# A change to a kernel

A Trainium2 kernel in raw Bass. Each change is traced through the code before it is run; then its result is given, and at the end why.

## The inputs

From the reference program:

~~~python
kernel_name = 'mk_dlrm_tower_d1_rec_r8_2a03e6'
~~~

The reference program's inputs, by name, type and shape:

~~~text
r_dense_features: float32 [2048, 128]
ids: int32 [2048, 26]
tbl_0: float32 [1000, 128]
tbl_1: float32 [1000, 128]
tbl_2: float32 [125000, 128]
tbl_3: float32 [1000, 128]
tbl_4: float32 [12500, 128]
tbl_5: float32 [1250, 128]
tbl_6: float32 [1000, 128]
tbl_7: float32 [12500, 128]
tbl_8: float32 [1000, 128]
tbl_9: float32 [1000, 128]
tbl_10: float32 [1250, 128]
tbl_11: float32 [1250, 128]
tbl_12: float32 [1000, 128]
tbl_13: float32 [1000, 128]
tbl_14: float32 [1250, 128]
tbl_15: float32 [1000, 128]
tbl_16: float32 [1250, 128]
tbl_17: float32 [1000, 128]
tbl_18: float32 [1000, 128]
tbl_19: float32 [1250, 128]
tbl_20: float32 [1250, 128]
tbl_21: float32 [12500, 128]
tbl_22: float32 [1250, 128]
tbl_23: float32 [1000, 128]
tbl_24: float32 [12500, 128]
tbl_25: float32 [1000, 128]
W_top1: float32 [479, 512]
b_top1: float32 [512]
W_top2: float32 [512, 256]
b_top2: float32 [256]
W_top3: float32 [256, 1]
~~~

## The kernel

This version passes the check below.

~~~python
import concourse.bass as bass
from concourse import mybir
from contextlib import ExitStack
NUM_HOT = 13
def dlrm_tower(nc, ids, dense, tables, ident, hot_ids, hot_tables, hot_rows, w1, b1, w2, b2, w3, out):
    fp32 = mybir.dt.float32
    fp32r = mybir.dt.float32r
    i16 = mybir.dt.int16
    i32 = mybir.dt.int32
    ALU = mybir.AluOpType
    ACT = mybir.ActivationFunctionType
    P = 128
    TILES = ids.shape[1]
    TURNS = TILES // 2
    NC = len(tables)
    NH = len(hot_tables)
    NR = NC + 1
    NF = NR + NH
    D = dense.shape[2]
    NJ = NF - 1
    HALF_K = 16
    SB = 2 * P
    HP_ROWS, HC = hot_rows.shape
    SLOTS = 3
    AHEAD = 4
    N1, N2 = w1.shape[1], w2.shape[1]
    C1, C2 = N1 // P, N2 // P
    PIECES, FILL = pair_pieces(NF)
    ZC = len(FILL)
    ZP = max(FILL)
    MOVED = 16 * len(PIECES)
    RELUS = C1 + C2
    GROUPS = [list(range(g, min(g + 4, NR))) for g in range(0, NR, 4)]
    NG = len(GROUPS)
    IDS_A = SLOTS
    HOT = [list(range(f, min(f + 2, NH))) for f in range(0, NH, 2)]
    assert NG == 4 and len(HOT) == 7 and C1 == 4 and C2 == 2
    TILE0 = [("hot", 0), ("hot", 1), ("rows", 0, 0), ("hot", 2), ("rows", 0, 1), ("rows", 0, 2), ("hot", 3),
             ("rows", 0, 3), ("hot", 4), ("hot", 5), ("hot", 6)]
    TILE1 = [("rows", 1, g) for g in range(NG)]
    UNITS = TILE0 + TILE1
    U = len(UNITS)
    BANKS = 3
    assert U % BANKS == 0
    STEPS = (TILE0[:7] + [("round_pairs",)] + TILE0[7:] + [("layer", "1a"), ("gram", 0)] + TILE1[:1]
             + [("layer", "1b")] + TILE1[1:3] + [("dense",)] + TILE1[3:] + [("layer", "2"), ("gram", 1), ("layer", "3")])
    ctx = ExitStack()
    with ctx:
        def sb(name, shape, dt=fp32):
            return ctx.enter_context(nc.sbuf_tensor(name, shape, dt))
        def sem(name):
            return ctx.enter_context(nc.semaphore(name))
        base = nc.sbuf_base
        lows = sb("lows", [P, NH * HC * D + (ZC + 1) * N1])
        hot_raw = lows[:, 0:NH * HC * D].rearrange("p (f c d) -> p f c d", f=NH, c=HC)
        w1_raw = lows[:, NH * HC * D:].rearrange("p (c n) -> p c n", n=N1)
        at = (base + 31) // 32 * 32
        hot_lo = nc.alloc_sbuf_tensor_at("hot_lo", [P, NH, HC, D], fp32r, offset=at)
        w1_lo = nc.alloc_sbuf_tensor_at("w1_lo", [P, ZC + 1, N1], fp32r, offset=at + NH * HC * D * 4)
        idx = sb("idx", [P, TILES, NC], i32)
        rows = sb("rows", [P, NR, D])
        feats = sb("feats", [D, 2, P, NF])
        dense_hi = sb("dense_hi", [D, SB], fp32r)
        dense_lo = sb("dense_lo", [D, SB], fp32r)
        gram = sb("gram", [P, NJ * P])
        pairs = sb("pairs", [P, ZC, SB])
        pairs_lo = pairs[:, :, :].bitcast(fp32r)
        pairs_hi = sb("pairs_hi", [P, ZC, SB], fp32r)
        h1 = sb("h1", [P, C1, SB])
        h2 = h1[:, 0:C2, :]
        ident_sb = sb("ident_sb", [P, P])
        w1_hi = sb("w1_hi", [P, ZC + 1, N1], fp32r)
        w2_sb = sb("w2_sb", [P, C1, N2])
        w3_sb = sb("w3_sb", [P, C2])
        b1_sb = sb("b1_sb", [P, C1])
        b2_sb = sb("b2_sb", [P, C2])
        hot_hi = sb("hot_hi", [P, NH, HC, D], fp32r)
        onehot = [sb(f"onehot{n}", [P, HC, SB], fp32r) for n in range(SLOTS)]
        hot_rows_sb = sb("hot_rows_sb", [P, HC])
        ids_b = sb("ids_b", [P, NH, SB], i16)
        y = gram[64:65, 0:TURNS * SB]
        psum = ctx.enter_context(nc.psum_tensor("psum", [P, 8, 512], fp32))
        FP, ROWS_P, GP, HP = (0, 1, 2), 3, (4, 5), (6, 7)
        LAST = (HP[0], FP[0], HP[1], FP[1])
        idx_in = sem("idx_in")
        dense_in = [sem(f"dense_in{t}") for t in range(2)]
        gathered = [[sem(f"gathered{t}_{g}") for g in range(NG)] for t in range(2)]
        raw_in = [sem(f"raw_in{f}") for f in range(NH)]
        ids_in = [sem(f"ids_in{n}") for n in range(2)]
        hot_rows_in = sem("hot_rows_in")
        ident_in = sem("ident_in")
        weights_in = sem("weights_in")
        raw_w1_in = sem("raw_w1_in")
        w1_rounded = sem("w1_rounded")
        w1_split = sem("w1_split")
        zeroed = sem("zeroed")
        pairs_rounded = sem("pairs_rounded")
        pairs_split = sem("pairs_split")
        dense_rounded = sem("dense_rounded")
        dense_split = sem("dense_split")
        hot_rounded = sem("hot_rounded")
        hot_split = sem("hot_split")
        row_numbers = sem("row_numbers")
        compared = sem("compared")
        hot_done = sem("hot_done")
        rows_done = sem("rows_done")
        feats_out = sem("feats_out")
        gram_done = [sem(f"gram_done{h}") for h in range(2)]
        gram_out = [sem(f"gram_out{h}") for h in range(2)]
        pairs_in = [sem(f"pairs_in{t}") for t in range(2)]
        mlp_a = sem("mlp_a")
        mlp_b = sem("mlp_b")
        relu_out = sem("relu_out")
        y_out = sem("y_out")
        stored = sem("stored")
        block = ctx.enter_context(nc.Block())
        def place(*unit):
            n = UNITS.index(unit)
            return n, FP[n % BANKS]
        def wait_feats(eng, s, *unit):
            eng.wait_ge(feats_out, U * s + place(*unit)[0] + 1)
        def wait_rows(eng, s, t, g):
            eng.wait_ge(rows_done, 2 * NG * s + NG * t + g + 1)
        def wait_rows_free(eng, s, t, g):
            if t == 1:
                wait_rows(eng, s, 0, g)
            elif s > 0:
                wait_rows(eng, s - 1, 1, g)
        def copy_gram(eng, copy, h, s, t, first):
            dst = gram[0:NJ, :].rearrange("i (j q h k) -> i j q h k", j=NJ, q=4, h=2)
            if t == 1:
                eng.wait_ge(pairs_in[0], MOVED * (s + 1))
            elif not first:
                eng.wait_ge(pairs_in[1], MOVED * s)
            eng.wait_ge(gram_done[h], 2 * s + t + 1)
            for q in range(4):
                copy(dst[:, :, q, h, :],
                     psum[32 * q:32 * q + NJ, GP[h], 0:HALF_K * NJ].rearrange(
                         "i (k j) -> i j k", j=NJ)).then_inc(gram_out[h], 1)
        def move_pairs(eng, t, pieces):
            for c, p0, n, j0, w in pieces:
                eng.dma_start(pairs[p0:p0 + n * w, c, t * P:(t + 1) * P],
                              gram[0:n, (j0 - 1) * P:(j0 - 1 + w) * P].rearrange(
                                  "i (j b) -> i j b", j=w)).then_inc(pairs_in[t], 16)
        LAST_HERE = PIECES[0::2]
        LAST_ACT = PIECES[1::2]
        @block.sync
        def _(sp):
            def load_ids(s, part):
                a, b = ((0, IDS_A), (IDS_A, NH))[part]
                if s > 0:
                    sp.wait_ge(compared, NH * (s - 1) + b)
                sp.dma_start(ids_b[:, a:b, :].rearrange("p f b -> p (f b)"),
                             hot_ids[s:s + 1, a * SB:b * SB].to_broadcast([P, (b - a) * SB])).then_inc(
                                 ids_in[part], 16)
            def load_dense(s, t):
                wait_rows_free(sp, s, t, 0)
                sp.dma_start(rows[:, 0, :], dense[2 * s + t, :, :]).then_inc(dense_in[t], 16)
            def wait_gram(s, t):
                if s == 0 and t == 0:
                    sp.wait_ge(zeroed, 1)
                elif t == 0:
                    sp.wait_ge(mlp_b, 2 * s - 1)
                for h in range(2):
                    sp.wait_ge(gram_out[h], 4 * (2 * s + t + 1))
            def load_table(f):
                src = hot_tables[f].rearrange("(p c) d -> p c d", c=HC)
                for a, b in ((0, 112), (112, HP_ROWS)):
                    sp.dma_start(hot_raw[a:b, f, :, :], src[a:b, :, :]).then_inc(raw_in[f], 16)
            sp.dma_start(hot_rows_sb[0:HP_ROWS, :], hot_rows).then_inc(hot_rows_in, 16)
            sp.dma_start(idx[:, :, :], ids).then_inc(idx_in, 16)
            sp.dma_start(ident_sb[:, :], ident).then_inc(ident_in, 16)
            load_ids(0, 0)
            load_table(0)
            load_table(1)
            load_table(2)
            load_dense(0, 0)
            load_table(3)
            load_ids(0, 1)
            for f in range(4, NH):
                load_table(f)
            sp.dma_start(w1_raw, w1.rearrange("(c p) n -> p c n", p=P)).then_inc(raw_w1_in, 16)
            sp.dma_start(w2_sb[:, :, :], w2.rearrange("(c p) n -> p c n", p=P)).then_inc(weights_in, 16)
            sp.dma_start(w3_sb[:, :], w3).then_inc(weights_in, 16)
            sp.dma_start(b1_sb[:, :], b1).then_inc(weights_in, 16)
            sp.dma_start(b2_sb[:, :], b2).then_inc(weights_in, 16)
            for s in range(TURNS):
                load_dense(s, 1)
                if s + 1 < TURNS:
                    load_ids(s + 1, 0)
                wait_gram(s, 0)
                move_pairs(sp, 0, PIECES)
                if s + 1 < TURNS:
                    load_ids(s + 1, 1)
                    load_dense(s + 1, 0)
                wait_gram(s, 1)
                move_pairs(sp, 1, PIECES if s + 1 < TURNS else LAST_HERE)
            sp.wait_ge(y_out, TURNS)
            sp.dma_start(out, y).then_inc(stored, 16)
            sp.wait_ge(stored, 16)
        @block.gpsimd
        def _(pool):
            pool.wait_ge(idx_in, 16)
            for s in range(TURNS):
                for t in range(2):
                    if s > 0 and t == 0:
                        pool.wait_ge(gram_done[1], 2 * s)
                    for g, features in enumerate(GROUPS):
                        wait_rows_free(pool, s, t, g)
                        for f in features:
                            if f > 0:
                                pool.indirect_dma_start(
                                    out=rows[:, f, :], out_offset=None, in_=tables[f - 1],
                                    in_offset=bass.IndirectOffsetOnAxis(ap=idx[:, 2 * s + t, f - 1:f], axis=0),
                                ).then_inc(gathered[t][g], 16)
        @block.vector
        def _(dve):
            def copy(o, x):
                return nc.vector.tensor_copy(o, x)
            def rest(f):
                dve.wait_ge(hot_rounded, f + 1)
                nc.vector.tensor_tensor(hot_lo[0:HP_ROWS, f, :, :].rearrange("p c d -> p (c d)"),
                                        hot_raw[0:HP_ROWS, f, :, :].rearrange("p c d -> p (c d)"),
                                        hot_hi[0:HP_ROWS, f, :, :].rearrange("p c d -> p (c d)").bitcast(fp32),
                                        ALU.subtract).then_inc(hot_split, 1)
            def compare(s, f, first):
                if f == 0 or f == IDS_A:
                    dve.wait_ge(ids_in[f // IDS_A], 16 * (s + 1))
                if f >= SLOTS:
                    dve.wait_ge(hot_done, NH * s + f - SLOTS + 1)
                elif not first:
                    dve.wait_ge(hot_done, NH * (s - 1) + (NH - 1 - (NH - 1 - f) % SLOTS) + 1)
                nc.vector.tensor_tensor(
                    onehot[f % SLOTS][0:HP_ROWS, :, :],
                    ids_b[0:HP_ROWS, f:f + 1, :].to_broadcast([HP_ROWS, HC, SB]),
                    psum[0:HP_ROWS, ROWS_P, 0:HC].rearrange("p (c o) -> p c o", o=1).to_broadcast(
                        [HP_ROWS, HC, SB]),
                    ALU.is_equal).then_inc(compared, 1)
            def rest_of_pairs(s):
                dve.wait_ge(pairs_rounded, s + 1)
                nc.vector.tensor_tensor(pairs_lo[0:ZP, :, :].rearrange("p c b -> p (c b)"),
                                        pairs[0:ZP, :, :].rearrange("p c b -> p (c b)"),
                                        pairs_hi[0:ZP, :, :].rearrange("p c b -> p (c b)").bitcast(fp32),
                                        ALU.subtract).then_inc(pairs_split, 1)
            def rest_of_dense(s):
                dve.wait_ge(dense_rounded, s + 1)
                nc.vector.tensor_tensor(dense_lo[:, :],
                                        feats[:, :, :, 0].rearrange("d t n -> d (t n)"),
                                        dense_hi[:, :].bitcast(fp32),
                                        ALU.subtract).then_inc(dense_split, 1)
            def turn(s, first, last):
                for f in range(SLOTS, NH):
                    compare(s, f, first)
                    if first:
                        rest(f)
                if first:
                    dve.wait_ge(w1_rounded, 1)
                    nc.vector.tensor_tensor(w1_lo[:, :, :].rearrange("p c n -> p (c n)"),
                                            w1_raw.rearrange("p c n -> p (c n)"),
                                            w1_hi[:, :, :].rearrange("p c n -> p (c n)").bitcast(fp32),
                                            ALU.subtract).then_inc(w1_split, 1)
                else:
                    rest_of_pairs(s - 1)
                if not last:
                    compare(s + 1, 0, False)
                copy_gram(dve, copy, 1, s, 0, first)
                if not last:
                    compare(s + 1, 1, False)
                    compare(s + 1, 2, False)
                rest_of_dense(s)
                copy_gram(dve, copy, 1, s, 1, first)
            nc.vector.memset(pairs[:, :, :], 0.0).then_inc(zeroed, 1)
            dve.wait_ge(row_numbers, 1)
            for f in range(SLOTS):
                compare(0, f, True)
                rest(f)
            turn(0, True, False)
            with dve.Fori(1, TURNS - 1) as s:
                turn(s, False, False)
            turn(TURNS - 1, False, True)
            rest_of_pairs(TURNS - 1)
        @block.scalar
        def _(act):
            def copy(o, x):
                return nc.scalar.activation(o, x, ACT.Copy)
            def round_hot(f):
                act.wait_ge(raw_in[f], 32)
                copy(hot_hi[0:HP_ROWS, f, :, :].rearrange("p c d -> p (c d)"),
                     hot_raw[0:HP_ROWS, f, :, :].rearrange("p c d -> p (c d)")).then_inc(hot_rounded, 1)
            def round_w1():
                act.wait_ge(raw_w1_in, 16)
                copy(w1_hi[:, :, :].rearrange("p c n -> p (c n)"),
                     w1_raw.rearrange("p c n -> p (c n)")).then_inc(w1_rounded, 1)
            def round_pairs(s):
                for t in range(2):
                    act.wait_ge(pairs_in[t], MOVED * (s + 1))
                copy(pairs_hi[0:ZP, :, :].rearrange("p c b -> p (c b)"),
                     pairs[0:ZP, :, :].rearrange("p c b -> p (c b)")).then_inc(pairs_rounded, 1)
            def copy_hot(s, u):
                n, bank = place("hot", u)
                a, w = HOT[u][0], len(HOT[u])
                act.wait_ge(hot_done, NH * s + a + w)
                copy(feats[:, :, :, NR + a:NR + a + w].rearrange("d t n f -> d (t n) f"),
                     psum[:, bank, 0:w * SB].rearrange("d (f n) -> d n f", f=w)).then_inc(feats_out, 1)
            def copy_rows(s, t, g, first):
                n, bank = place("rows", t, g)
                w = len(GROUPS[g])
                wait_rows(act, s, t, g)
                if g == 0 and not first:
                    act.wait_ge(dense_split, s)
                copy(feats[:, t, :, 4 * g:4 * g + w],
                     psum[:, bank, 0:w * P].rearrange("d (f n) -> d n f", f=w)).then_inc(feats_out, 1)
            def round_dense(s):
                for t in range(2):
                    wait_feats(act, s, "rows", t, 0)
                copy(dense_hi[:, :], feats[:, :, :, 0].rearrange("d t n -> d (t n)")).then_inc(dense_rounded, 1)
            def relu(dst, bias, bank, chunks):
                for n, c in enumerate(chunks):
                    nc.scalar.activation(dst[:, c, :], psum[:, bank, n * SB:(n + 1) * SB], ACT.Relu,
                                         bias=bias[:, c:c + 1]).then_inc(relu_out, 1)
            def last_layer1(s):
                for c in range(C1):
                    act.wait_ge((mlp_a, mlp_b)[c // 2], 2 * s + 1)
                    nc.scalar.activation(h1[:, c, :], psum[:, LAST[c], 0:SB], ACT.Relu,
                                         bias=b1_sb[:, c:c + 1]).then_inc(relu_out, 1)
            def layer1a(s):
                act.wait_ge(mlp_a, 2 * s + 1)
                relu(h1, b1_sb, HP[0], (0, 1))
            def layer1b(s):
                act.wait_ge(mlp_b, 2 * s + 1)
                relu(h1, b1_sb, HP[1], (2, 3))
            def layer2(s):
                act.wait_ge(mlp_a, 2 * s + 2)
                relu(h2, b2_sb, HP[0], (0, 1))
            def layer3(s):
                act.wait_ge(mlp_b, 2 * s + 2)
                copy(y[:, bass.ds(s * SB, SB)], psum[0:1, HP[1], 0:SB]).then_inc(y_out, 1)
            layers = {"1a": layer1a, "1b": layer1b, "2": layer2, "3": layer3}
            def turn(s, first):
                for kind, *n in STEPS:
                    if kind == "hot":
                        copy_hot(s, *n)
                        if first:
                            for f in (2 * n[0] + AHEAD, 2 * n[0] + AHEAD + 1):
                                if f < NH:
                                    round_hot(f)
                            if n[0] == len(HOT) - 1:
                                round_w1()
                    elif kind == "rows":
                        copy_rows(s, *n, first)
                    elif kind == "gram":
                        copy_gram(act, copy, 0, s, *n, first)
                    elif kind == "dense":
                        round_dense(s)
                    elif kind == "round_pairs" and not first:
                        round_pairs(s - 1)
                    elif kind == "layer" and not first:
                        layers[n[0]](s - 1)
            act.wait_ge(hot_rows_in, 16)
            copy(psum[0:HP_ROWS, ROWS_P, 0:HC], hot_rows_sb[0:HP_ROWS, :]).then_inc(row_numbers, 1)
            for f in range(AHEAD):
                round_hot(f)
            turn(0, True)
            act.wait_ge(weights_in, 16 * 4)
            with act.Fori(1, TURNS) as s:
                turn(s, False)
            for h in range(2):
                act.wait_ge(gram_out[h], 8 * TURNS)
            move_pairs(act, 1, LAST_ACT)
            round_pairs(TURNS - 1)
            last_layer1(TURNS - 1)
            layer2(TURNS - 1)
            layer3(TURNS - 1)
        @block.tensor
        def _(pe):
            def wait_bank(s, n):
                if not (isinstance(s, int) and U * s + n < BANKS):
                    pe.wait_ge(feats_out, U * s + n - BANKS + 1)
            def hot(s, u, first):
                n, bank = place("hot", u)
                wait_bank(s, n)
                for f in HOT[u]:
                    pe.wait_ge(compared, NH * s + f + 1)
                    for part in (hot_hi, hot_lo):
                        if first:
                            pe.wait_ge(hot_rounded if part is hot_hi else hot_split, f + 1)
                        for c in range(HC):
                            mm = nc.tensor.matmul(psum[:, bank, (f % 2) * SB:(f % 2 + 1) * SB],
                                                  part[0:HP_ROWS, f, c, :],
                                                  onehot[f % SLOTS][0:HP_ROWS, c, :],
                                                  start=(part is hot_hi and c == 0),
                                                  stop=(part is hot_lo and c == HC - 1))
                    mm.then_inc(hot_done, 1)
            def transposes(s, t, g):
                n, bank = place("rows", t, g)
                if g == 0:
                    pe.wait_ge(dense_in[t], 16 * (s + 1))
                pe.wait_ge(gathered[t][g], 16 * sum(f > 0 for f in GROUPS[g]) * (s + 1))
                wait_bank(s, n)
                for m, f in enumerate(GROUPS[g]):
                    mm = nc.tensor.transpose(psum[:, bank, m * P:(m + 1) * P], rows[:, f, :], ident_sb[:, :])
                mm.then_inc(rows_done, 1)
            def grams(s, t, first):
                wait_feats(pe, s, *(TILE0, TILE1)[t][-1])
                for h in range(2):
                    if not (first and t == 0):
                        pe.wait_ge(gram_out[h], 4 * (2 * s + t))
                    for k in range(HALF_K):
                        for q in range(4):
                            n = 32 * q + HALF_K * h + k
                            mm = nc.tensor.matmul(psum[32 * q:32 * q + NJ, GP[h], k * NJ:(k + 1) * NJ],
                                                  feats[:, t, n, 0:NJ], feats[:, t, n, 1:NF],
                                                  start=True, stop=True)
                    mm.then_inc(gram_done[h], 1)
            def layer1_piece(o, c, n):
                z = (n - 1) % (ZC + 1)
                if n == 0:
                    rows_in, x_hi, x_lo = D, dense_hi[:, :], dense_lo[:, :]
                else:
                    rows_in, x_hi, x_lo = FILL[z], pairs_hi[0:FILL[z], z, :], pairs_lo[0:FILL[z], z, :]
                w_hi, w_lo = (w[0:rows_in, z, c * P:(c + 1) * P] for w in (w1_hi, w1_lo))
                nc.tensor.matmul(o, w_hi, x_hi, start=(n == 0), stop=False)
                nc.tensor.matmul(o, w_hi, x_lo, start=False, stop=False)
                return nc.tensor.matmul(o, w_lo, x_hi, start=False, stop=(n == ZC))
            def layer1(half, done):
                for c in (2 * half, 2 * half + 1):
                    for n in range(ZC + 1):
                        mm = layer1_piece(psum[:, HP[half], (c % 2) * SB:(c % 2 + 1) * SB], c, n)
                mm.then_inc(done, 1)
            def last_layer1(s):
                pe.wait_ge(dense_split, s + 1)
                pe.wait_ge(relu_out, RELUS * s)
                pe.wait_ge(y_out, s)
                pe.wait_ge(feats_out, U * (s + 1))
                for c in range(C1):
                    layer1_piece(psum[:, LAST[c], 0:SB], c, 0)
                pe.wait_ge(pairs_split, s + 1)
                for c in range(C1):
                    for n in range(1, ZC + 1):
                        mm = layer1_piece(psum[:, LAST[c], 0:SB], c, n)
                    if c % 2 == 1:
                        mm.then_inc((mlp_a, mlp_b)[c // 2], 1)
            def layer1a(s):
                pe.wait_ge(pairs_split, s + 1)
                pe.wait_ge(dense_split, s + 1)
                pe.wait_ge(w1_split, 1)
                if not (isinstance(s, int) and s == 0):
                    pe.wait_ge(relu_out, RELUS * s)
                layer1(0, mlp_a)
            def layer1b(s):
                if not (isinstance(s, int) and s == 0):
                    pe.wait_ge(y_out, s)
                layer1(1, mlp_b)
            def layer2(s):
                pe.wait_ge(relu_out, RELUS * s + 2)
                for m in range(C2):
                    for c in range(C1):
                        if m == 0 and c > 1:
                            pe.wait_ge(relu_out, RELUS * s + c + 1)
                        mm = nc.tensor.matmul(psum[:, HP[0], m * SB:(m + 1) * SB],
                                              w2_sb[:, c, m * P:(m + 1) * P], h1[:, c, :],
                                              start=(c == 0), stop=(c == C1 - 1))
                mm.then_inc(mlp_a, 1)
            def layer3(s):
                pe.wait_ge(relu_out, RELUS * (s + 1))
                for m in range(C2):
                    mm = nc.tensor.matmul(psum[0:1, HP[1], 0:SB], w3_sb[:, m:m + 1], h2[:, m, :],
                                          start=(m == 0), stop=(m == C2 - 1))
                mm.then_inc(mlp_b, 1)
            layers = {"1a": layer1a, "1b": layer1b, "2": layer2, "3": layer3}
            def turn(s, first):
                for kind, *n in STEPS:
                    if kind == "hot":
                        hot(s, *n, first)
                    elif kind == "rows":
                        transposes(s, *n)
                    elif kind == "gram":
                        grams(s, *n, first)
                    elif kind == "layer" and not first:
                        layers[n[0]](s - 1)
            pe.wait_ge(ident_in, 16)
            turn(0, True)
            pe.wait_ge(weights_in, 16 * 4)
            with pe.Fori(1, TURNS) as s:
                turn(s, False)
            last_layer1(TURNS - 1)
            layer2(TURNS - 1)
            layer3(TURNS - 1)
def pair_pieces(nf):
    blocks, top = [], nf - 1
    while top > 0:
        w = min(3, top)
        blocks.append((top, top - w + 1, w))
        top -= w
    size = [n * w for n, _, w in blocks]
    def place(fill, at):
        if at == len(blocks):
            return []
        for c in range(len(fill)):
            if fill[c] + size[at] <= 128:
                rest = place(fill[:c] + [fill[c] + size[at]] + fill[c + 1:], at + 1)
                if rest is not None:
                    return [c] + rest
        return None
    chunks = -(-sum(size) // 128)
    while (placed := place([0] * chunks, 0)) is None:
        chunks += 1
    fill, pieces = [0] * chunks, []
    for c, (n, j0, w) in zip(placed, blocks):
        pieces.append((c, fill[c], n, j0, w))
        fill[c] += n * w
    return pieces, fill
def kernel(**inputs):
    import numpy as np
    import concourse.bacc as bacc
    from concourse.bass_utils import run_bass_kernel_spmd
    ids = np.asarray(inputs["ids"])
    dense = np.asarray(inputs["r_dense_features"])
    w1 = np.asarray(inputs["W_top1"])
    tables = [np.asarray(inputs[f"tbl_{f}"]) for f in range(ids.shape[1])]
    batch, d = dense.shape
    nf = len(tables) + 1
    hot = [f for f, x in enumerate(tables) if x.shape[0] == 1000][:NUM_HOT]
    cold = [f for f in range(len(tables)) if f not in hot]
    order = [0] + [f + 1 for f in cold + hot]
    def by_tile(a):
        return a.reshape(batch // 128, 128, -1)
    pieces, fill = pair_pieces(nf)
    rows = np.full((len(fill) + 1, 128), -1)
    row_of = {(i, j): n for n, (i, j) in enumerate(zip(*np.triu_indices(nf, 1)))}
    for c, p0, n, j0, w in pieces:
        for i in range(n):
            for j in range(j0, j0 + w):
                if i < j:
                    rows[c, p0 + w * i + j - j0] = row_of[tuple(sorted((order[i], order[j])))]
    rows[-1, :d] = len(row_of) + np.arange(d)
    padded = np.concatenate([w1, np.zeros((1, w1.shape[1]), w1.dtype)])
    arrays = {
        "ids": by_tile(ids)[:, :, cold].transpose(1, 0, 2),
        "dense": by_tile(dense),
        "ident": np.eye(128, dtype=np.float32),
        "hot_ids": np.ascontiguousarray(ids[:, hot].T).view(np.int16)[:, 0::2].reshape(
            len(hot), batch // 256, 256).transpose(1, 0, 2).reshape(batch // 256, -1),
        "hot_rows": np.arange(1000, dtype=np.float32).reshape(125, 8),
        "w1": padded[rows.ravel()],
        "b1": np.asarray(inputs["b_top1"]).reshape(-1, 128).T,
        "w2": np.asarray(inputs["W_top2"]),
        "b2": np.asarray(inputs["b_top2"]).reshape(-1, 128).T,
        "w3": np.asarray(inputs["W_top3"]).reshape(-1, 128).T,
    }
    for f, x in enumerate(tables):
        arrays[f"table{f}"] = x
    arrays = {k: np.ascontiguousarray(v) for k, v in arrays.items()}
    nc = bacc.Bacc("TRN2", target_bir_lowering=False, num_devices=1, dynamic_dma_scratch_size=8192)
    ap = {k: nc.dram_tensor(k, v.shape, mybir.dt.from_np(v.dtype), kind="ExternalInput").ap()
          for k, v in arrays.items()}
    out = nc.dram_tensor("out", (1, batch), mybir.dt.float32, kind="ExternalOutput").ap()
    dlrm_tower(nc, ap["ids"], ap["dense"], [ap[f"table{f}"] for f in cold], ap["ident"], ap["hot_ids"],
               [ap[f"table{f}"] for f in hot], ap["hot_rows"],
               ap["w1"], ap["b1"], ap["w2"], ap["b2"], ap["w3"], out)
    r = run_bass_kernel_spmd(nc, [arrays], core_ids=[0])
    return r.results[0]["out"].reshape(batch, 1)
~~~

## The check

Each version is built for the chip and then run in the instruction-level simulator with its race detector on. The run must end, and the outputs must be finite and agree with the reference within bounds. A version can fail by a data race, a semaphore race, a deadlock, NaN or inf, wrong values, a read of memory that it has not written, or a refusal by the build. The simulator fills memory that was never written with NaN and refuses most reads of bytes that still belong to an earlier tile.

## Change 1, to the kernel above

~~~diff
--- before.py
+++ after.py
@@ -1,7 +1,7 @@
 import concourse.bass as bass
 from concourse import mybir
 from contextlib import ExitStack
-NUM_HOT = 13
+NUM_HOT = 12
 def dlrm_tower(nc, ids, dense, tables, ident, hot_ids, hot_tables, hot_rows, w1, b1, w2, b2, w3, out):
     fp32 = mybir.dt.float32
     fp32r = mybir.dt.float32r
@@ -21,7 +21,7 @@
     HALF_K = 16
     SB = 2 * P
     HP_ROWS, HC = hot_rows.shape
-    SLOTS = 3
+    SLOTS = 4
     AHEAD = 4
     N1, N2 = w1.shape[1], w2.shape[1]
     C1, C2 = N1 // P, N2 // P
@@ -33,7 +33,7 @@
     GROUPS = [list(range(g, min(g + 4, NR))) for g in range(0, NR, 4)]
     NG = len(GROUPS)
     IDS_A = SLOTS
-    HOT = [list(range(f, min(f + 2, NH))) for f in range(0, NH, 2)]
+    HOT = [[f, f + 1] for f in range(0, NH - 2, 2)] + [[NH - 2], [NH - 1]]
     assert NG == 4 and len(HOT) == 7 and C1 == 4 and C2 == 2
     TILE0 = [("hot", 0), ("hot", 1), ("rows", 0, 0), ("hot", 2), ("rows", 0, 1), ("rows", 0, 2), ("hot", 3),
              ("rows", 0, 3), ("hot", 4), ("hot", 5), ("hot", 6)]
@@ -85,6 +85,7 @@
         idx_in = sem("idx_in")
         dense_in = [sem(f"dense_in{t}") for t in range(2)]
         gathered = [[sem(f"gathered{t}_{g}") for g in range(NG)] for t in range(2)]
+        gathered_last = [[sem(f"gathered_last{t}_{g}") for g in range(NG)] for t in range(2)]
         raw_in = [sem(f"raw_in{f}") for f in range(NH)]
         ids_in = [sem(f"ids_in{n}") for n in range(2)]
         hot_rows_in = sem("hot_rows_in")
@@ -126,6 +127,8 @@
                 wait_rows(eng, s, 0, g)
             elif s > 0:
                 wait_rows(eng, s - 1, 1, g)
+        def wait_gathered(eng, s, t, g):
+            eng.wait_ge(gathered[t][g], 16 * (sum(f > 0 for f in GROUPS[g]) - 1) * (s + 1))
         def copy_gram(eng, copy, h, s, t, first):
             dst = gram[0:NJ, :].rearrange("i (j q h k) -> i j q h k", j=NJ, q=4, h=2)
             if t == 1:
@@ -200,19 +203,26 @@
             sp.wait_ge(stored, 16)
         @block.gpsimd
         def _(pool):
+            def wait_landed(s, t, g):
+                if g > 0:
+                    wait_gathered(pool, s, t, g - 1)
+                elif t == 0:
+                    wait_gathered(pool, s - 1, 1, NG - 1)
             pool.wait_ge(idx_in, 16)
             for s in range(TURNS):
                 for t in range(2):
-                    if s > 0 and t == 0:
-                        pool.wait_ge(gram_done[1], 2 * s)
                     for g, features in enumerate(GROUPS):
                         wait_rows_free(pool, s, t, g)
+                        if s > 0:
+                            wait_landed(s, t, g)
+                        if s > 0 and t == 0 and g == 1:
+                            pool.wait_ge(gram_done[1], 2 * s)
                         for f in features:
                             if f > 0:
                                 pool.indirect_dma_start(
                                     out=rows[:, f, :], out_offset=None, in_=tables[f - 1],
                                     in_offset=bass.IndirectOffsetOnAxis(ap=idx[:, 2 * s + t, f - 1:f], axis=0),
-                                ).then_inc(gathered[t][g], 16)
+                                ).then_inc((gathered_last if f == features[-1] else gathered)[t][g], 16)
         @block.vector
         def _(dve):
             def copy(o, x):
@@ -268,6 +278,8 @@
                     compare(s + 1, 1, False)
                     compare(s + 1, 2, False)
                 rest_of_dense(s)
+                if not last:
+                    compare(s + 1, 3, False)
                 copy_gram(dve, copy, 1, s, 1, first)
             nc.vector.memset(pairs[:, :, :], 0.0).then_inc(zeroed, 1)
             dve.wait_ge(row_numbers, 1)
@@ -379,13 +391,13 @@
             def hot(s, u, first):
                 n, bank = place("hot", u)
                 wait_bank(s, n)
-                for f in HOT[u]:
+                for m, f in enumerate(HOT[u]):
                     pe.wait_ge(compared, NH * s + f + 1)
                     for part in (hot_hi, hot_lo):
                         if first:
                             pe.wait_ge(hot_rounded if part is hot_hi else hot_split, f + 1)
                         for c in range(HC):
-                            mm = nc.tensor.matmul(psum[:, bank, (f % 2) * SB:(f % 2 + 1) * SB],
+                            mm = nc.tensor.matmul(psum[:, bank, m * SB:(m + 1) * SB],
                                                   part[0:HP_ROWS, f, c, :],
                                                   onehot[f % SLOTS][0:HP_ROWS, c, :],
                                                   start=(part is hot_hi and c == 0),
@@ -395,7 +407,8 @@
                 n, bank = place("rows", t, g)
                 if g == 0:
                     pe.wait_ge(dense_in[t], 16 * (s + 1))
-                pe.wait_ge(gathered[t][g], 16 * sum(f > 0 for f in GROUPS[g]) * (s + 1))
+                wait_gathered(pe, s, t, g)
+                pe.wait_ge(gathered_last[t][g], 16 * (s + 1))
                 wait_bank(s, n)
                 for m, f in enumerate(GROUPS[g]):
                     mm = nc.tensor.transpose(psum[:, bank, m * P:(m + 1) * P], rows[:, f, :], ident_sb[:, :])
~~~

### Trace

1. Hunks in order.
- `NUM_HOT` 13→12: `NH`, `NC`, `NR`, and the shapes of `lows`, `hot_hi`, `hot_lo`, `ids_b`, `idx`, `rows`.
- `SLOTS` 3→4: the `onehot` list, `IDS_A`, the `hot_done` arithmetic.
- `HOT`: pairs, then two singles.
- New semaphores `gathered_last[t][g]` and helper `wait_gathered`.
- Pool: `wait_landed`, the `gram_done[1]` wait moved to `g == 1`, the last gather of a group on its own semaphore.
- DVE: `compare(s + 1, 3, False)` after `rest_of_dense(s)`.
- PE `hot`: column index `m` instead of `f % 2`.
- PE `transposes`: two waits instead of one.

2. Shapes. The transpose output `psum[:, bank, ...]` spans 128 partitions, so `D` = 128. `C1 == 4` and `C2 == 2` give N1 = 512, N2 = 256. The inputs list 26 tables, which fits the old assertions, so NF = 27. NH = 12, NC = 14, NR = 15. `GROUPS` is [0-3], [4-7], [8-11], [12-14], so NG = 4. `HOT` is five pairs up to [8, 9], then [10], [11]: seven units. U stays 15. Both assertions hold.

3. Does SBUF still fit? Old bytes per partition, small tensors rounded up to 32 and TILES taken as 16: lows 53248+8192; idx 832; rows 7168; feats 27648; dense_hi and dense_lo 2048; gram 13312; pairs and pairs_hi 6144 (ZC = 3 from block sizes 78, 69, 60, 51, 42, 33, 24, 15, 4); h1 4096; ident 512; w1_hi 8192; w2 4096; w3, b1, b2 96; hot_hi 53248; onehot 24576; hot_rows 32; ids_b 6656. The sum is 220096. The changes are onehot +8192, lows −4096, hot_hi −4096, ids_b −512, rows +512, idx +64, so 220160. The 224 KiB active size in the Trainium skill's SBUF page, less the 8192 bytes of scratch this kernel asks for, is 221184. That leaves 1024 bytes before any nonzero `nc.sbuf_base`. The value of that base is not printed; growth is only 64 bytes, so a refusal would need the old version to be within 64 bytes of the limit. `hot_lo` and `w1_lo` use the same `NH * HC * D` as `lows`, so the aliases still line up.

4. Are the one-hot slots protected? `compare(s, f)` for f ≥ 4 waits `hot_done >= 12*s + f - 3`, the count after feature f−4, the previous user of slot f % 4. For f < 4 the formula is `NH - 1 - (NH - 1 - f) % SLOTS`: f=0 → 8, f=1 → 9, f=2 → 10, f=3 → 11, each in slot f. The new `compare(s + 1, 3)` therefore waits 12*s+12, after feature 11 of turn s. Every previous reader is covered.

5. Does `compared` still count in feature order? DVE issues (s+1, 0), then 1, 2, then 3, then 4 to 11 in the next turn. Value 12*s+f+1 therefore means feature f is ready, which is what PE waits for. In the last turn all four early compares are skipped together.

6. Are the ids ready and not overwritten? Part 0 is ids_b[:, 0:4], and `load_ids(s, 0)` waits `compared >= 12*(s-1) + 4`, past compare 3. Part 1 waits 12*(s-1)+12. Feature 3 has no `ids_in` wait of its own, but `compare(s + 1, 0)`, earlier on the same queue, waits `ids_in[0]` for 16*(s+2), which covers all four columns. Feature 4 matches `f == IDS_A` and waits for part 1.

7. Can the late compare 3 form a cycle? It follows `rest_of_dense(s)`, which needs `dense_rounded`, hence `rows 1,0` of turn s on ACT. Those need gathers and PE transposes of turn s, none of which needs compare (s+1, 3). SP at turn s+1 reaches `load_ids(s + 2, 0)`, waiting 12*(s+1)+4, only after `wait_gram(s, 1)`, which needs DVE's second gram copy, issued after compare 3. The chain runs forward.

8. First turn: do rounding and splitting keep up? ACT rounds 0-3 first, and DVE's opening loop runs compare and rest for 0-3. `rest(4)` needs `hot_rounded` 5, given after `copy_hot(0)` at `hot_done` 2; features 0 and 1 are ready. `rest(6)` needs `copy_hot(1)` at `hot_done` 4, from features 2 and 3. `rest(8)` needs `copy_hot(2)` at 6, `rest(10)` needs `copy_hot(3)` at 8. Features 10 and 11 are rounded there, and units 4 to 6 add none because `f < NH` fails. `round_w1` still runs at unit 6. No wait points ahead of its own supplier.

9. Do the single units write and read the same columns? Feature 11 under `f % 2` would have landed at 256:512, while `copy_hot` reads `0:w * SB` = 0:256. With `enumerate`, m = 0, so both use 0:256. For pairs m equals f % 2. In a pair, the second `start` clears bits of the bank, as the PSUM page of the Trainium skill describes, but the first group is complete by then. `copy_hot` waits 12*s+11 and 12*s+12 for the singles; the feats columns end at 15+12 = 27.

10. Gather counts. Group 0 gathers f = 1, 2, 3: two on `gathered`, one on `gathered_last`. Groups 1 and 2: three and one. Group 3 (12, 13, 14): two and one. `wait_gathered` gives 32, 48, 48, 32 times (s+1); the last-gather wait is 16*(s+1). PE makes both waits before the transposes, so all columns have landed.

11. Can an increment of a later turn meet a wait early? The next gather on `gathered[t][g]` is issued only after `wait_rows_free`, whose `rows_done` value PE posts after its own waits on this semaphore. Each wait needs every increment issued so far, so partial completions of several DMAs cannot stand in for one another.

12. Pool waits. At (1,0,0) it waits `gathered[1][3] >= 32*1`, gathers already issued in turn 0. At (1,0,1) it waits `gathered[0][0] >= 64`, issued just before, then `gram_done[1] >= 2`. At (1,1,0) `wait_landed` has no branch to take, so no landing is required; rows freedom still holds. The last turn has the same form. PE's gram (s−1, 1) needs only rows of turn s−1, so moving the wait past group 0 cannot block it.

13. Did the moved `gram_done` wait guard memory? Before it, group 0 of turn s now writes rows 1-3. Their readers are the transposes of (s−1, 1, 0), ordered by `wait_rows(eng, s - 1, 1, g)`. Grams read `feats`, not `rows`. The wait guarded no bytes of this group.

14. Remaining places. The indices reach `idx[..., 13:14]` with NC = 14. The host derives `order`, `hot_ids` and the weight rows from the shorter `hot`. Eight semaphores are added and one `raw_in` removed, below the 256 on the core, of which some are reserved. At most 28 gathers per turn stand in the Pool ring; the Trainium skill gives no count limit for them.

15. Weighing. No ordering gap or miscount was found. The riskiest new access is the DVE write of `onehot[3]` for the next turn, closed by `hot_done` at 12*s+12; the SBUF margin is the leftover doubt. A pass is the forecast.

Verdict before the run: it passes the check (chance of passing: 88 in 100).

### Result

The version passed the check. It also gave the right result on a Trainium2 chip.

## Why change 1 passed

A near version failed with a semaphore race:

~~~text
SemaphoreRace: Pool (I-424) waits for semaphore $110 gathered1_3 >= 32, which can be met by Pool (I-414) (incremented it to 16), Pool (I-417) (incremented it to 32) and also by Pool (I-417) (incremented it to 32), Pool (I-420) (incremented it to 48): on hardware the wait may pass after either.
~~~

From that version to this one:

~~~diff
--- before.py
+++ after.py
@@ -86,4 +86,5 @@
         dense_in = [sem(f"dense_in{t}") for t in range(2)]
         gathered = [[sem(f"gathered{t}_{g}") for g in range(NG)] for t in range(2)]
+        gathered_last = [[sem(f"gathered_last{t}_{g}") for g in range(NG)] for t in range(2)]
         raw_in = [sem(f"raw_in{f}") for f in range(NH)]
         ids_in = [sem(f"ids_in{n}") for n in range(2)]
@@ -127,4 +128,6 @@
             elif s > 0:
                 wait_rows(eng, s - 1, 1, g)
+        def wait_gathered(eng, s, t, g):
+            eng.wait_ge(gathered[t][g], 16 * (sum(f > 0 for f in GROUPS[g]) - 1) * (s + 1))
         def copy_gram(eng, copy, h, s, t, first):
             dst = gram[0:NJ, :].rearrange("i (j q h k) -> i j q h k", j=NJ, q=4, h=2)
@@ -203,7 +206,7 @@
             def wait_landed(s, t, g):
                 if g > 0:
-                    pool.wait_ge(gathered[t][g - 1], 16 * (sum(f > 0 for f in GROUPS[g - 1]) * (s + 1) - 1))
+                    wait_gathered(pool, s, t, g - 1)
                 elif t == 0:
-                    pool.wait_ge(gathered[1][NG - 1], 16 * (len(GROUPS[NG - 1]) * s - 1))
+                    wait_gathered(pool, s - 1, 1, NG - 1)
             pool.wait_ge(idx_in, 16)
             for s in range(TURNS):
@@ -220,5 +223,5 @@
                                     out=rows[:, f, :], out_offset=None, in_=tables[f - 1],
                                     in_offset=bass.IndirectOffsetOnAxis(ap=idx[:, 2 * s + t, f - 1:f], axis=0),
-                                ).then_inc(gathered[t][g], 16)
+                                ).then_inc((gathered_last if f == features[-1] else gathered)[t][g], 16)
         @block.vector
         def _(dve):
@@ -405,5 +408,6 @@
                 if g == 0:
                     pe.wait_ge(dense_in[t], 16 * (s + 1))
-                pe.wait_ge(gathered[t][g], 16 * sum(f > 0 for f in GROUPS[g]) * (s + 1))
+                wait_gathered(pe, s, t, g)
+                pe.wait_ge(gathered_last[t][g], 16 * (s + 1))
                 wait_bank(s, n)
                 for m, f in enumerate(GROUPS[g]):
~~~

The place most likely to break is Pool's throttle, which waits for all but the newest gather of a group. In the near version every gather of a group incremented one semaphore. At s=1, t=0, g=0, `16 * (len(GROUPS[NG - 1]) * s - 1)` is 16*(3*1-1) = 32, while three gathers of group 3 could bring it to 48.

The message names that wait, `gathered1_3 >= 32`, and the pairs that can meet it: I-414 with I-417, or I-417 with I-420. So 32 does not show which gathers have landed. The skill's DMA page gives the same rule: DMAs in flight that share a semaphore can fill a count with partial completions.

In this version `(gathered_last if f == features[-1] else gathered)[t][g]` moves the last gather elsewhere. `wait_gathered` then needs 16*(3-1)*1 = 32, which is every increment issued on `gathered[1][3]` by then. The next ones come later in Pool's own program. PE adds `gathered_last[t][g]` at 16*(s+1), so the transposes still wait for all rows, and `wait_rows_free` holds back the next turn's increments until PE has passed its waits.

The trace in hindsight. The forecast was right. Steps 10 and 11 decided it: the counts 32, 48, 48, 32 per turn, and "Each wait needs every increment issued so far".

Step 12 has one false reason, "needs only rows of turn s−1": `wait_feats` in `grams` for tile 1 waits for all 15 units of the turn, hot ones included. Its conclusion stands, because none of those units needs the next turn's gathers.

Steps 2 and 3 use 27 features and 16 tiles; the build's success settles the space doubt, though not the unprinted base. The run also leaves no cycle from the late compare, and the ring doubt of step 14 did not materialise.

To carry over. When a DMA throttle waits for fewer completions than have been issued on a shared semaphore, check whether different DMAs can meet the count; each increment that the wait does not count should be ordered after the wait or after the increments that it counts.
